# A change to a kernel

A Trainium2 kernel in raw Bass for eight cores. Each change is traced through the code before it is run; then its result is given, and at the end why.

## The inputs

From the reference program:

~~~python
kernel_name = 'mk_adj_resnorm_d2_adj_r2_579776'
_drawn_inputs = setup_inputs
def setup_inputs(seed: int=0):
    np.random.seed(seed)
    _w = jnp.asarray
    def _rec_inputs():
        import jax
        import jax.numpy as jnp
        _gk = jax.random.key(seed)
        x = 7.22e-05 + 1 * jax.random.normal(jax.random.fold_in(_gk, 1), (8, 1024, 256), jnp.float32)
        _w = (1.0 + jnp.arange(1024, dtype=jnp.float32)) ** (-0.5)
        _w = _w / _w.mean()
        _pij = jnp.clip(0.0078125 * _w[:, None] * _w[None, :], 0.0, 1.0)
        _a = jax.random.uniform(jax.random.fold_in(_gk, 2), (8, 1024, 1024)) < _pij
        _a = jnp.logical_or(_a, jnp.swapaxes(_a, -1, -2))
        _a = jnp.logical_or(_a, jnp.eye(1024, dtype=bool))
        _af = _a.astype(jnp.float32)
        _af = _af * jax.random.uniform(jax.random.fold_in(_gk, 3), (8, 1024, 1024), jnp.float32, 0.05, 1)
        adj = _af
        return (x, adj)
    x, adj = _rec_inputs()
    def _L0_gnn_setup():
        import jax, jax.numpy as jnp
        import numpy as np
        key = jax.random.key(seed)
        k1, k2, k3 = jax.random.split(key, 3)
        B, N, F, D = (8, 1024, 256, 256)
        x = jax.random.normal(k1, (B, N, F), dtype=jnp.float32)
        a = jax.random.uniform(k2, (B, N, N), dtype=jnp.float32)
        kernel = jax.random.normal(k3, (F, D), dtype=jnp.float32) * (1.0 / np.sqrt(F))
        return {'x': x, 'a': a, 'kernel': kernel}
    _L0_gnn_all = _L0_gnn_setup()
    _L0_gnn_in = {k: v for k, v in _L0_gnn_all.items() if k in ('kernel',)}
    del _L0_gnn_all
    def _L1_gnn_setup():
        import jax, jax.numpy as jnp
        import numpy as np
        EPS = 1e-06
        key = jax.random.key(seed)
        k1, k2, k3 = jax.random.split(key, 3)
        B, N, F, O = (8, 2048, 256, 256)
        x = jax.random.normal(k1, (B, N, F), dtype=jnp.float32)
        adj = jax.random.uniform(k2, (B, N, N), dtype=jnp.float32)
        W = jax.random.normal(k3, (O, 2 * F), dtype=jnp.float32) * (1.0 / np.sqrt(2 * F))
        return {'x': x, 'adj': adj, 'W': W}
    _L1_gnn_all = _L1_gnn_setup()
    _L1_gnn_in = {k: v for k, v in _L1_gnn_all.items() if k in ('W',)}
    del _L1_gnn_all
    return {'x': x, 'adj': adj, 'L0_gnn_kernel': _L0_gnn_in['kernel'], 'L1_gnn_W': _L1_gnn_in['W']}
def setup_inputs(seed=0):
    import zlib
    import numpy as np
    out = dict(_drawn_inputs(seed))
    spreads = {}
    factors = {}
    for name, (base, spread) in spreads.items():
        noise = np.random.default_rng([zlib.crc32(name.encode()), seed]).standard_normal(out[name].shape)
        drawn = base * np.exp(spread * noise) if base else spread * noise
        out[name] = jnp.asarray(drawn.astype(out[name].dtype))
    for name, factor in factors.items():
        out[name] = (out[name] * factor).astype(out[name].dtype)
    return out
~~~

## The kernel

This version passes the check below. Parts that the changes do not touch are left out, as marked.

~~~python
import concourse.bass as bass
from concourse import mybir
from contextlib import ExitStack
P = 128
def graph_layers(nc: bass.Bass, adjt: bass.AP, x: bass.AP, xt: bass.AP, k0: bass.AP, w1: bass.AP, out: bass.AP):
    fp32, fp16, bf16, u32 = mybir.dt.float32, mybir.dt.float16, mybir.dt.bfloat16, mybir.dt.uint32
    ALU = mybir.AluOpType
    ACT = mybir.ActivationFunctionType
    AX = mybir.AxisListType
    T = adjt.shape[0]
    F = x.shape[2]
    FT = F // P
    PIECES = xt.shape[0]
    PER = T // PIECES
# ... lines 15 to 24 stand in the diff
    WARM_UPS = 16
    assert T == 8 and PER == 2 and FT == 2
    OF_ADJ, OF_W, COLUMNS = [0, 1, 2, 4, 5, 6, 7, 8], 3, 9
    BATCHES = [(0, 1), (1, 1), (2, 1), (3, 2), (5, 1), (6, 1), (7, 2)]
    WA3, A67 = 3, 6
    BATCH_OF = [0, 1, 2, 3, 4, 5, 6, 6]
    ctx = ExitStack()
    with ctx:
        def sb(name, shape, dt=fp32):
            return ctx.enter_context(nc.sbuf_tensor(name, shape, dt))
        def ps(name):
            return ctx.enter_context(nc.psum_tensor(name, [P, 512], fp32))
        def sem(name):
            return ctx.enter_context(nc.semaphore(name))
        def sems(name, n):
# ... lines 40 to 46 stand in the diff
        x_in, x_up = sb("x_in", [P, T, F]), sb("x_up", [P, T, F])
# ... lines 48 to 67 stand in the diff
        agg_ps = [ps(f"agg_ps{i}") for i in range(3)]
# ... lines 69 to 75 stand in the diff
            return slice(PER * p, PER * (p + 1))
        def y_pair(p):
            return y_banks[p][:].rearrange("p (t f) -> p t f", t=PER)
        def half(h):
            return slice(h * F // 2, (h + 1) * F // 2)
        def last_bank(h):
            return agg1_ps[(T - 1 + h) % LATE]
# ... lines 83 to 97 stand in the diff
        tr_done, x1th_ready, x1tl_ready = sem("tr_done"), sem("x1th_ready"), sem("x1tl_ready")
        uz_done, u_ready, zh_ready, zl_ready = sem("uz_done"), sem("u_ready"), sem("zh_ready"), sem("zl_ready")
# ... lines 100 to 105 stand in the diff
        def _(sp):
            def load_xt(p):
# ... lines 108 to 129 stand in the diff
                sp.wait_ge(out_ready, end)
                sp.dma_start(out[:, first:end], res[:, first:end]).then_inc(stored, 16)
            sp.wait_ge(stored, 16 * len(STORES))
        @block.gpsimd
        def _(pool):
            nc.gpsimd.memset(ident[:], 0.0).then_inc(ident_zero, 1)
            pool.wait_ge(ident_zero, 1)
# ... lines 137 to 177 stand in the diff
            def project_y(p):
                pe.wait_ge(xt_loaded[p], 16)
                for t in range(PER):
                    for k in range(FT):
                        last = nc.tensor.matmul(y_pair(p)[:, t], xt_in[:, p, k, t * P:(t + 1) * P], k_in[:, k],
                                                start=(k == 0), stop=(k == FT - 1))
                last.then_inc(y_done, 1)
            def sum_rows(i):
                pe.wait_ge(abs_ready, i // PER + 1)
                for k in range(FT):
# ... lines 188 to 193 stand in the diff
                    if BATCH_OF[i] == b:
# ... lines 195 to 215 stand in the diff
            def high_y_low(i):
                for k in range(T):
                    if i == 0 and k % PER == 0:
                        pe.wait_ge(yl_ready, k // PER + 1)
                    nc.tensor.matmul(agg_ps[i % 3][:, 0:F], adj_block(adj_h, i, k), y_l[:, k], start=False, stop=False)
            def low_y_high(i):
                pe.wait_ge(adjl_ready, i + 1)
                for k in range(T):
                    last = nc.tensor.matmul(agg_ps[i % 3][:, 0:F + 1], adj_block(adj_l, i, k), y_h[:, k, 0:F + 1],
                                            start=False, stop=(k == T - 1))
                last.then_inc(agg0_done, 1)
            def aggregate1(i, first=0, end=T):
# ... lines 228 to 234 stand in the diff
                    else:
                        pe.wait_ge(v_ready, i - LATE + 1)
                for k in range(first, end):
                    if i < LATE:
                        pe.wait_ge(zl_ready, k + 1)
                    nc.tensor.matmul(bank[:, 0:F], adj_block(adj_h, i, k), z_h[:, k], start=(k == 0), stop=False)
                    nc.tensor.matmul(bank[:, 0:F], adj_block(adj_h, i, k), z_l[:, k], start=False, stop=False)
                    last = nc.tensor.matmul(bank[:, 0:F], adj_block(adj_l, i, k), z_h[:, k], start=False, stop=(k == T - 1))
                if end == T:
                    last.then_inc(agg1_done, 1)
            def aggregate1_last():
                i = T - 1
                for h in range(2):
                    bank = last_bank(h)[:, half(h)]
                    pe.wait_ge(v_ready, i + h - LATE + 1)
                    for k in range(T):
                        nc.tensor.matmul(bank, adj_block(adj_h, i, k), z_h[:, k, half(h)], start=(k == 0), stop=False)
                        nc.tensor.matmul(bank, adj_block(adj_h, i, k), z_l[:, k, half(h)], start=False, stop=False)
                        last = nc.tensor.matmul(bank, adj_block(adj_l, i, k), z_h[:, k, half(h)], start=False, stop=(k == T - 1))
                    last.then_inc(agg1_done, 1)
            def transpose_x1(i):
# ... lines 256 to 261 stand in the diff
            def project_uz(i):
                pe.wait_ge(x1tl_ready, i + 1)
# ... lines 264 to 277 stand in the diff
                nc.tensor.matmul(agg_ps[2][:, 0:2 * P], warm[:, 0:P], warm[:], start=True, stop=True)
            pe.wait_ge(k_loaded, 16)
# ... lines 280 to 300 stand in the diff
            high_y_high(1)
            high_y_low(1)
            low_y_high(1)
            sum_magnitudes(WA3)
            high_y_high(2)
# ... lines 306 to 361 stand in the diff
            def root(layer, i):
                act.wait_ge(moments_ready[layer], i + 1)
                if layer == 0:
                    act.wait_ge(eps0_ready, BATCH_OF[i] + 1)
                nc.scalar.activation(std[:, layer, i:i + 1], moments[:, layer, i, 1:2], ACT.Sqrt, bias=eps1[:] if layer else col(eps0, i),
                                     scale=1.0 if layer else 1.0 / X1_UP ** 2).then_inc(std_ready[layer], 1)
            def x1t_high(i):
# ... lines 369 to 375 stand in the diff
            def take_u(i):
                if i == 0:
                    act.wait_ge(inv_w_ready, 1)
                act.wait_ge(zl_ready, i + 1)
# ... lines 380 to 412 stand in the diff
            for i in range(T):
# ... lines 414 to 442 stand in the diff
                nc.vector.scalar_tensor_tensor(adj_l[:, i], adj_in[:, i], col(scale, OF_ADJ[i]), adj_h[:, i],
                                               ALU.mult, ALU.subtract).then_inc(adjl_ready, 1)
            def w_low():
                dve.wait_ge(wh_ready, 1)
                nc.vector.scalar_tensor_tensor(w_l[:], w_in[:], col(scale, OF_W), w_h[:], ALU.mult, ALU.subtract).then_inc(wl_ready, 1)
            def add_x(i):
                if i == 0:
                    dve.wait_ge(masked_ready, 1)
                dve.wait_ge(agg0_done, i + 1)
                dve.wait_ge(xup_ready, i + 1)
                nc.vector.scalar_tensor_tensor(pre0[:, i], agg_ps[i % 3][:, 0:F], col(masked, i), x_up[:, i], ALU.max, ALU.add).then_inc(pre0_ready, 1)
            def sums(layer, i):
                dve.wait_ge((pre0_ready, pre1_ready)[layer], i + 1)
# ... lines 456 to 460 left out
            def negate_mean(i):
                dve.wait_ge(moments_ready[0], i + 1)
                nc.vector.tensor_scalar(col(less_mean, i), moments[:, 0, i, 0:1], -1.0, None, ALU.mult).then_inc(less_ready, 1)
            def inverse_root(layer, i):
                dve.wait_ge(std_ready[layer], i + 1)
                nc.vector.reciprocal(rstd[:, layer, i:i + 1], std[:, layer, i:i + 1]).then_inc(rstd_ready[layer], 1)
            def norm1(i):
                dve.wait_ge(rstd_ready[1], i + 1)
                nc.vector.tensor_scalar(res[:, i], pre1[:, i % 2], moments[:, 1, i, 0:1], rstd[:, 1, i:i + 1], ALU.subtract, ALU.mult).then_inc(out_ready, 1)
            def keep_degree(i):
                dve.wait_ge(agg0_done, i + 1)
# ... lines 472 to 479 stand in the diff
            def norm0_first(i):
                add_x(i)
                keep_degree(i)
                sums(0, i)
                variance(0, i)
                negate_mean(i)
            def inverse_degrees():
                nc.vector.tensor_scalar(deg_q[:], col(scale, OF_W), Z_DOWN, None, ALU.mult).then_inc(deg_step, 1)
                for first, end in ((0, 3), (3, T)):
                    nc.vector.tensor_scalar(deg_least[:, first:end], scale[:, OF_ADJ[first]:OF_ADJ[end - 1] + 1], DEG_EPS, None, ALU.mult).then_inc(deg_step, 1)
                dve.wait_ge(deg_kept_ready, T)
                dve.wait_ge(deg_step, 3)
                nc.vector.tensor_tensor(deg[:], deg_kept[:], deg_least[:], ALU.max).then_inc(deg_step, 1)
                dve.wait_ge(deg_step, 4)
                nc.vector.tensor_scalar(deg_scaled[:], deg[:], deg_q[:], None, ALU.mult).then_inc(deg_step, 1)
                dve.wait_ge(deg_step, 5)
                nc.vector.reciprocal(rdeg[:], deg_scaled[:]).then_inc(rdeg_ready, 1)
            def divide(i):
# ... lines 498 to 501 left out
                nc.vector.scalar_tensor_tensor(v[:, i % 2], agg1_ps[i % LATE][:, 0:F], rdeg[:, i:i + 1], u[:, i],
                                               ALU.mult, ALU.add).then_inc(v_ready, 1)
            def residual(i):
                dve.wait_ge(v_ready, i + 1)
                nc.vector.scalar_tensor_tensor(pre1[:, i % 2], v[:, i % 2], 0.0, x1[:, i], ALU.max, ALU.add).then_inc(pre1_ready, 1)
            def divide_half(h):
                dve.wait_ge(u_ready, T)
                dve.wait_ge(agg1_done, T + h)
                nc.vector.scalar_tensor_tensor(v[:, (T - 1) % 2, half(h)], last_bank(h)[:, half(h)], rdeg[:, T - 1:T],
                                               u[:, T - 1, half(h)], ALU.mult, ALU.add).then_inc(v_ready, 1)
            def residual_half(h):
                dve.wait_ge(v_ready, T + h)
                nc.vector.scalar_tensor_tensor(pre1[:, (T - 1) % 2, half(h)], v[:, (T - 1) % 2, half(h)], 0.0, x1[:, T - 1, half(h)],
                                               ALU.max, ALU.add).then_inc(pre1_ready, 1)
# ... lines 516 to 617 stand in the diff
            sums(1, 0)
            for i in range(1, T - 2):
                divide(i)
                variance(1, i - 1)
                residual(i)
                inverse_root(1, i - 1)
                sums(1, i)
                norm1(i - 1)
            i, last = T - 2, T - 1
            variance(1, i - 1)
            inverse_root(1, i - 1)
# ... lines 629 to 635 left out
            inverse_root(1, i)
# ... lines 637 to 640 left out
            variance(1, last)
            norm1(i)
            inverse_root(1, last)
            norm1(last)
def kernel(x, adj, L0_gnn_kernel, L1_gnn_W):
    import numpy as np
    import concourse.bacc as bacc
    from concourse.bass_utils import run_bass_kernel_spmd
    x, adj, k0, w1 = (np.asarray(a) for a in (x, adj, L0_gnn_kernel, L1_gnn_W))
    B, N, F = x.shape
    T, FT = N // P, F // P
    PIECES = T // 2
    split = {
        "adjt": adj.reshape(B, T, P, T, P).transpose(0, 1, 4, 3, 2).reshape(B, T, P, T * P),
        "x": x.reshape(B, T, P, F).transpose(0, 2, 1, 3),
        "xt": x.reshape(B, PIECES, N // PIECES, FT, P).transpose(0, 1, 4, 3, 2),
    }
    shared = {
        "k0": k0.reshape(FT, P, F).transpose(1, 0, 2),
        "w1": w1.reshape(F, 2, FT, P).transpose(3, 2, 1, 0).reshape(P, FT, 2 * F),
# ... lines 661 to 665 left out
    out = nc.dram_tensor("out", (P, T, F), mybir.dt.float32, kind="ExternalOutput").ap()
    graph_layers(nc, aps["adjt"], aps["x"], aps["xt"], aps["k0"], aps["w1"], out)
    results = run_bass_kernel_spmd(nc, per_core, core_ids=list(range(B))).results
    return np.stack([r["out"].transpose(1, 0, 2).reshape(N, F) for r in results])
~~~

## The check

Each version is built for the chip and then run in the instruction-level simulator with its race detector on. The run must end, and the outputs must be finite and agree with the reference within bounds. A version can fail by a data race, a semaphore race, a deadlock, NaN or inf, wrong values, a read of memory that it has not written, or a refusal by the build. The simulator fills memory that was never written with NaN and refuses most reads of bytes that still belong to an earlier tile.

## Change 1, to the kernel above

~~~diff
--- before.py
+++ after.py
@@ -15,10 +15,10 @@
     N = T * P
     LN_EPS = 1e-5
     DEG_EPS = 1e-6
-    TOP = 2.0 ** 14
+    DOWN = 2.0 ** -13
     LEAST = 2.0 ** -20
+    LEAST_Y = 2.0 ** -10
     EXPONENT = 0x7F800000
-    Y_TOP = 2.0 ** 5
     X1_UP = 2.0 ** 11
     Z_DOWN = 2.0 ** -19
     MASKED = 2.0 ** 40
@@ -40,7 +40,8 @@
             return [sem(f"{name}{i}") for i in range(n)]
         warm = sb("warm", [P, 2 * P], fp16)
         ident = sb("ident", [P, P])
-        ones = sb("ones", [P, P], bf16)
+        ones = sb("ones", [P, 1], bf16)
+        down, least, least_y = sb("down", [P, P], bf16), sb("least", [P, 2], bf16), sb("least_y", [P, 1], bf16)
         ones_row = sb("ones_row", [1, P])
         k_in, w_in = sb("k_in", [P, FT, F]), sb("w_in", [P, FT, 2 * F])
         xt_in, xt_abs = sb("xt_in", [P, PIECES, FT, PER * P]), sb("xt_abs", [P, PIECES, FT, PER * P], bf16)
@@ -48,20 +49,20 @@
         adj_in = sb("adj_in", [P, T, N])
         adj_h, adj_l = sb("adj_h", [P, T, N], fp16), sb("adj_l", [P, T, N], fp16)
         w_h, w_l = sb("w_h", [P, FT, 2 * F], fp16), sb("w_l", [P, FT, 2 * F], fp16)
+        y = sb("y", [P, T, F])
         y_h, y_l = sb("y_h", [P, T, F + 2], fp16), sb("y_l", [P, T, F], fp16)
         z_h, z_l = sb("z_h", [P, T, F], fp16), sb("z_l", [P, T, F], fp16)
         pre0, x1 = sb("pre0", [P, T, F]), sb("x1", [P, T, F])
-        x1t_h, x1t_l = sb("x1t_h", [P, 2, FT, P], fp16), sb("x1t_l", [P, 2, FT, P], fp16)
+        x1t_h, x1t_l = sb("x1t_h", [P, T, FT, P], fp16), sb("x1t_l", [P, T, FT, P], fp16)
         u, v, pre1, res = sb("u", [P, T, F]), sb("v", [P, 2, F]), sb("pre1", [P, 2, F]), sb("res", [P, T, F])
         stats, moments = sb("stats", [P, 2, T, 6]), sb("moments", [P, 2, T, 2])
         last_stats = sb("last_stats", [P, 2, 6])
         std, rstd, less_mean = sb("std", [P, 2, T]), sb("rstd", [P, 2, T]), sb("less_mean", [P, T])
         eps1, root_first = sb("eps1", [P, 1]), sb("root_first", [P, 1])
-        k_mag, x_mags, x_mag = sb("k_mag", [P, 1]), sb("x_mags", [P, PIECES]), sb("x_mag", [P, 1])
-        k_top, k_row, x_top = sb("k_top", [1, 1]), sb("k_row", [1, P]), sb("x_top", [1, 1])
-        y_raw, y_s, masked = sb("y_raw", [P, 1]), sb("y_s", [P, 1]), sb("masked", [P, T])
+        k_mag, k_top, k_row, k_down = sb("k_mag", [P, 1]), sb("k_top", [1, 1]), sb("k_row", [1, P]), sb("k_down", [P, P], bf16)
+        x_sums, y_s, masked = sb("x_sums", [P, PIECES], bf16), sb("y_s", [P, 1]), sb("masked", [P, T])
         mag = sb("mag", [P, COLUMNS], bf16)
-        raw_inv, scale, inv_w = sb("raw_inv", [P, COLUMNS]), sb("scale", [P, COLUMNS]), sb("inv_w", [P, 1])
+        scale, inv_w = sb("scale", [P, COLUMNS]), sb("inv_w", [P, 1])
         up, eps0 = sb("up", [P, T]), sb("eps0", [P, T])
         deg, deg_least, deg_q = sb("deg", [P, T]), sb("deg_least", [P, T]), sb("deg_q", [P, 1])
         deg_kept, deg_scaled, rdeg = sb("deg_kept", [P, T]), sb("deg_scaled", [P, T]), sb("rdeg", [P, T])
@@ -69,7 +70,7 @@
         sum_ps = ps("sum_ps")
         tr_ps, uz_ps = [ps(f"tr_ps{i}") for i in range(2)], [ps(f"uz_ps{i}") for i in range(2)]
         y_banks = uz_ps + tr_ps
-        k_top_ps, x_top_ps, y_top_ps, mask_ps = agg_ps[0], agg_ps[1], sum_ps, agg_ps[2]
+        k_ps, y_sum_ps, mask_ps = agg_ps[0], agg_ps[1], agg_ps[2]
         agg1_ps = [sum_ps, agg_ps[2], agg_ps[0], agg_ps[1]]
         LATE = len(agg1_ps)
         def pair(p):
@@ -83,15 +84,15 @@
         def col(tile, c):
             return tile[:, c:c + 1]
         k_loaded, w_loaded, stored = sem("k_loaded"), sem("w_loaded"), sem("stored")
-        xt_loaded, adj_loaded, x_loaded = sems("xt_loaded", PIECES), sems("adj_loaded", T), sems("x_loaded", 2)
+        xt_loaded, adj_loaded, x_loaded = sems("xt_loaded", PIECES), sems("adj_loaded", T), sems("x_loaded", 3)
         warm_ready, ident_zero, ident_ready, consts = sem("warm_ready"), sem("ident_zero"), sem("ident_ready"), sem("consts")
         k_mag_ready, k_top_done, k_top_ready, k_row_ready = sem("k_mag_ready"), sem("k_top_done"), sem("k_top_ready"), sem("k_row_ready")
-        x_mags_ready, x_mag_ready, x_top_done, x_top_ready = sem("x_mags_ready"), sem("x_mag_ready"), sem("x_top_done"), sem("x_top_ready")
-        y_top_done, y_raw_ready, ys_ready = sem("y_top_done"), sem("y_raw_ready"), sem("ys_ready")
+        k_all_done, k_down_ready, y_sum_done, ys_ready = sem("k_all_done"), sem("k_down_ready"), sem("y_sum_done"), sem("ys_ready")
+        yf_ready = sems("yf_ready", PIECES)
         abs_ready, mask_done, masked_ready = sem("abs_ready"), sem("mask_done"), sem("masked_ready")
         mag_ready, w_mag_ready = sems("mag_ready", T), sem("w_mag_ready")
-        sum_done, raw_ready, scale_ready, up_ready = (sems(n, len(BATCHES)) for n in ("sum_done", "raw_ready", "scale_ready", "up_ready"))
-        eps0_ready, xup_ready, inv_w_ready = sem("eps0_ready"), sem("xup_ready"), sem("inv_w_ready")
+        sum_done, scale_ready = sems("sum_done", len(BATCHES)), sems("scale_ready", len(BATCHES))
+        up_ready, eps0_ready, xup_ready, inv_w_ready = sem("up_ready"), sem("eps0_ready"), sem("xup_ready"), sem("inv_w_ready")
         y_done, yh_ready, yl_ready = sem("y_done"), sem("yh_ready"), sem("yl_ready")
         adjh_ready, adjl_ready, wh_ready, wl_ready = sem("adjh_ready"), sem("adjl_ready"), sem("wh_ready"), sem("wl_ready")
         agg0_done, pre0_ready, less_ready, x1_ready = sem("agg0_done"), sem("pre0_ready"), sem("less_ready"), sem("x1_ready")
@@ -100,6 +101,8 @@
         deg_kept_ready, deg_step, rdeg_ready = sem("deg_kept_ready"), sem("deg_step"), sem("rdeg_ready")
         agg1_done, v_ready, pre1_ready, out_ready = sem("agg1_done"), sem("v_ready"), sem("pre1_ready"), sem("out_ready")
         stats_ready, moments_ready, std_ready, rstd_ready = (sems(n, 2) for n in ("stats_ready", "moments_ready", "std_ready", "rstd_ready"))
+        X_PARTS = [(0, 2), (2, 4), (4, T)]
+        X_PART_OF = [0, 0, 1, 1, 2, 2, 2, 2]
         STORES = [(0, T // 2), (T // 2, T - 2), (T - 2, T - 1), (T - 1, T)]
         block = ctx.enter_context(nc.Block())
         @block.sync
@@ -108,22 +111,22 @@
                 sp.dma_start(xt_in[:, p], xt[p]).then_inc(xt_loaded[p], 16)
             def load_adj(i):
                 sp.dma_start(adj_in[:, i], adjt[i]).then_inc(adj_loaded[i], 16)
-            def load_x(h):
-                at = slice(h * T // 2, (h + 1) * T // 2)
-                sp.dma_start(x_in[:, at], x[:, at]).then_inc(x_loaded[h], 16)
+            def load_x(part):
+                first, end = X_PARTS[part]
+                sp.dma_start(x_in[:, first:end], x[:, first:end]).then_inc(x_loaded[part], 16)
             sp.dma_start(k_in[:], k0).then_inc(k_loaded, 16)
-            for p in range(PIECES - 1):
+            for p in range(PIECES):
                 load_xt(p)
             load_adj(0)
-            load_xt(PIECES - 1)
             load_adj(1)
+            load_x(0)
             load_adj(2)
-            load_x(0)
+            sp.dma_start(w_in[:], w1).then_inc(w_loaded, 16)
             load_adj(3)
-            sp.dma_start(w_in[:], w1).then_inc(w_loaded, 16)
+            load_x(1)
             load_adj(4)
             load_adj(5)
-            load_x(1)
+            load_x(2)
             load_adj(6)
             load_adj(7)
             for first, end in STORES:
@@ -137,41 +140,47 @@
             nc.gpsimd.affine_select(out=ident[:], in_=ident[:], compare_op=ALU.not_equal, fill=1.0, base=0,
                                     pattern=[[-1, P]], channel_multiplier=1).then_inc(ident_ready, 1)
             nc.gpsimd.memset(ones_row[:], 1.0).then_inc(consts, 1)
+            nc.gpsimd.memset(eps1[:], LN_EPS * X1_UP ** 2).then_inc(consts, 1)
+            nc.gpsimd.memset(down[:], DOWN).then_inc(consts, 1)
+            nc.gpsimd.memset(least[:], LEAST / P).then_inc(consts, 1)
+            nc.gpsimd.memset(least_y[:], LEAST_Y / P).then_inc(consts, 1)
             nc.gpsimd.memset(ones[:], 1.0).then_inc(consts, 1)
             nc.gpsimd.memset(y_h[:, :, F:F + 2], 1.0).then_inc(consts, 1)
-            nc.gpsimd.memset(eps1[:], LN_EPS * X1_UP ** 2).then_inc(consts, 1)
+            def y_high(p):
+                pool.wait_ge(ys_ready, 1)
+                pool.wait_ge(yf_ready[p], 1)
+                nc.gpsimd.tensor_scalar(y_h[:, pair(p), 0:F], y[:, pair(p)], y_s[:], 1.0, ALU.mult, ALU.mult).then_inc(yh_ready, 1)
             def adj_high(i):
                 pool.wait_ge(scale_ready[BATCH_OF[i]], 1)
                 nc.gpsimd.tensor_scalar(adj_h[:, i], adj_in[:, i], col(scale, OF_ADJ[i]), 1.0, ALU.mult, ALU.mult).then_inc(adjh_ready, 1)
             def x_scaled(i):
-                pool.wait_ge(x_loaded[i * 2 // T], 16)
-                pool.wait_ge(up_ready[BATCH_OF[i]], 1)
+                nc.gpsimd.tensor_scalar(col(up, i), col(scale, OF_ADJ[i]), y_s[:], 1.0, ALU.mult, ALU.mult).then_inc(up_ready, 1)
+                pool.wait_ge(x_loaded[X_PART_OF[i]], 16)
+                pool.wait_ge(up_ready, i + 1)
                 nc.gpsimd.tensor_scalar(x_up[:, i], x_in[:, i], col(up, i), 1.0, ALU.mult, ALU.mult).then_inc(xup_ready, 1)
+                nc.gpsimd.tensor_scalar(col(eps0, i), col(up, i), col(up, i), LN_EPS / X1_UP ** 2, ALU.mult, ALU.mult).then_inc(eps0_ready, 1)
             def norm0(i):
                 pool.wait_ge(rstd_ready[0], i + 1)
                 pool.wait_ge(less_ready, i + 1)
                 nc.gpsimd.tensor_scalar(x1[:, i], pre0[:, i], col(less_mean, i), rstd[:, 0, i:i + 1], ALU.add, ALU.mult).then_inc(x1_ready, 1)
-            for i in range(3):
+            y_high(0)
+            y_high(1)
+            adj_high(0)
+            y_high(2)
+            y_high(3)
+            x_scaled(0)
+            adj_high(1)
+            x_scaled(1)
+            for i in range(2, T - 2):
                 adj_high(i)
-            x_scaled(0)
-            x_scaled(1)
-            adj_high(3)
-            x_scaled(2)
-            norm0(0)
-            x_scaled(3)
-            adj_high(4)
-            norm0(1)
-            adj_high(5)
-            norm0(2)
-            x_scaled(4)
-            adj_high(6)
-            norm0(3)
-            x_scaled(5)
-            adj_high(7)
-            norm0(4)
-            x_scaled(6)
-            x_scaled(7)
-            for i in range(5, T):
+                x_scaled(i)
+                norm0(i - 2)
+            adj_high(T - 2)
+            adj_high(T - 1)
+            x_scaled(T - 2)
+            norm0(T - 4)
+            x_scaled(T - 1)
+            for i in range(T - 3, T):
                 norm0(i)
         @block.tensor
         def _(pe):
@@ -188,6 +197,9 @@
                     last = nc.tensor.matmul(mask_ps[:, i:i + 1], xt_abs[:, i // PER, k, i % PER * P:(i % PER + 1) * P], ones[:, 0:1],
                                             start=(k == 0), stop=(k == FT - 1))
                 last.then_inc(mask_done, 1)
+            def sum_x(p):
+                pe.wait_ge(abs_ready, p + 1)
+                nc.tensor.matmul(y_sum_ps[:, 0:1], k_down[:], x_sums[:, p:p + 1], start=(p == 0), stop=False)
             def sum_magnitudes(b):
                 first, count = BATCHES[b]
                 for i in range(T):
@@ -195,21 +207,21 @@
                         pe.wait_ge(mag_ready[i], 1)
                 if b == WA3:
                     pe.wait_ge(w_mag_ready, 1)
-                if b == 0:
-                    pe.wait_ge(y_raw_ready, 1)
-                else:
-                    pe.wait_ge(raw_ready[b - 1], 1)
-                nc.tensor.matmul(sum_ps[:, first:first + count], ones[:], mag[:, first:first + count], start=True, stop=True).then_inc(sum_done[b], 1)
+                if b > 0:
+                    pe.wait_ge(scale_ready[b - 1], 1)
+                nc.tensor.matmul(sum_ps[:, first:first + count], down[:], mag[:, first:first + count], start=True, stop=False)
+                nc.tensor.matmul(sum_ps[:, first:first + count], down[:], least[:, 0:count], start=False, stop=True).then_inc(sum_done[b], 1)
             def adj_block(part, i, k):
                 return part[:, i, k * P:(k + 1) * P]
-            def high_y_high(i):
-                pe.wait_ge(adjh_ready, i + 1)
-                if i == 2:
-                    pe.wait_ge(masked_ready, 1)
-                if i >= 3:
-                    pe.wait_ge(pre0_ready, i - 2)
-                    pe.wait_ge(deg_kept_ready, i - 2)
-                for k in range(T):
+            def high_y_high(i, first=0, end=T):
+                if first == 0:
+                    pe.wait_ge(adjh_ready, i + 1)
+                    if i == 2:
+                        pe.wait_ge(masked_ready, 1)
+                    if i >= 3:
+                        pe.wait_ge(pre0_ready, i - 2)
+                        pe.wait_ge(deg_kept_ready, i - 2)
+                for k in range(first, end):
                     if i == 0 and k % PER == 0:
                         pe.wait_ge(yh_ready, k // PER + 1)
                     nc.tensor.matmul(agg_ps[i % 3][:, 0:F + 1], adj_block(adj_h, i, k), y_h[:, k, 0:F + 1], start=(k == 0), stop=False)
@@ -228,7 +240,7 @@
                 bank = agg1_ps[i % LATE]
                 if first == 0:
                     if i == 0:
-                        pe.wait_ge(raw_ready[A67], 1)
+                        pe.wait_ge(scale_ready[A67], 1)
                     elif i < LATE:
                         pe.wait_ge(pre0_ready, i + 5)
                         pe.wait_ge(deg_kept_ready, i + 5)
@@ -256,6 +268,8 @@
                 pe.wait_ge(x1_ready, i + 1)
                 if i >= 2:
                     pe.wait_ge(x1tl_ready, i - 1)
+                else:
+                    pe.wait_ge(yf_ready[2 + i], 1)
                 for k in range(FT):
                     last = nc.tensor.transpose(tr_ps[i % 2][:, k * P:(k + 1) * P], x1[:, i, k * P:(k + 1) * P], ident[:])
                 last.then_inc(tr_done, 1)
@@ -264,14 +278,16 @@
                 if i >= 2:
                     pe.wait_ge(u_ready, i - 1)
                     pe.wait_ge(zl_ready, i - 1)
+                else:
+                    pe.wait_ge(yf_ready[i], 1)
                 pe.wait_ge(wh_ready, 1)
                 for k in range(FT):
-                    nc.tensor.matmul(uz_ps[i % 2][:], x1t_h[:, i % 2, k], w_h[:, k], start=(k == 0), stop=False)
-                    nc.tensor.matmul(uz_ps[i % 2][:], x1t_l[:, i % 2, k], w_h[:, k], start=False, stop=False)
+                    nc.tensor.matmul(uz_ps[i % 2][:], x1t_h[:, i, k], w_h[:, k], start=(k == 0), stop=False)
+                    nc.tensor.matmul(uz_ps[i % 2][:], x1t_l[:, i, k], w_h[:, k], start=False, stop=False)
                 if i == 0:
                     pe.wait_ge(wl_ready, 1)
                 for k in range(FT):
-                    last = nc.tensor.matmul(uz_ps[i % 2][:], x1t_h[:, i % 2, k], w_l[:, k], start=False, stop=(k == FT - 1))
+                    last = nc.tensor.matmul(uz_ps[i % 2][:], x1t_h[:, i, k], w_l[:, k], start=False, stop=(k == FT - 1))
                 last.then_inc(uz_done, 1)
             pe.wait_ge(warm_ready, 1)
             for _ in range(WARM_UPS):
@@ -280,21 +296,23 @@
             project_y(0)
             pe.wait_ge(ident_ready, 1)
             pe.wait_ge(k_mag_ready, 1)
-            nc.tensor.transpose(k_top_ps[0:1, 0:P], k_mag[:], ident[:]).then_inc(k_top_done, 1)
+            nc.tensor.transpose(k_ps[0:1, 0:P], k_mag[:], ident[:]).then_inc(k_top_done, 1)
             project_y(1)
+            pe.wait_ge(consts, 7)
+            pe.wait_ge(k_row_ready, 1)
+            nc.tensor.matmul(k_ps[:, P:2 * P], ones_row[:], k_row[:], start=True, stop=True).then_inc(k_all_done, 1)
             project_y(2)
+            pe.wait_ge(k_down_ready, 1)
+            for p in range(PIECES):
+                sum_x(p)
+            nc.tensor.matmul(y_sum_ps[:, 0:1], down[:], least_y[:], start=False, stop=True).then_inc(y_sum_done, 1)
             project_y(3)
-            pe.wait_ge(x_mag_ready, 1)
-            nc.tensor.transpose(x_top_ps[0:1, 0:P], x_mag[:], ident[:]).then_inc(x_top_done, 1)
-            pe.wait_ge(consts, 4)
             for i in range(T):
                 sum_rows(i)
-            pe.wait_ge(k_row_ready, 1)
-            pe.wait_ge(x_top_ready, 1)
-            nc.tensor.matmul(y_top_ps[:, 0:1], k_row[:], x_top[:], start=True, stop=True).then_inc(y_top_done, 1)
             sum_magnitudes(0)
-            high_y_high(0)
+            high_y_high(0, 0, PER)
             sum_magnitudes(1)
+            high_y_high(0, PER, T)
             high_y_low(0)
             low_y_high(0)
             sum_magnitudes(2)
@@ -306,56 +324,47 @@
             high_y_low(2)
             transpose_x1(0)
             low_y_high(2)
-            sum_magnitudes(4)
-            high_y_high(3)
-            project_uz(0)
-            high_y_low(3)
-            transpose_x1(1)
-            low_y_high(3)
-            sum_magnitudes(5)
-            high_y_high(4)
-            project_uz(1)
-            high_y_low(4)
-            transpose_x1(2)
-            low_y_high(4)
-            sum_magnitudes(A67)
-            for i in range(5, T):
+            for i in range(3, T):
+                if i + 1 <= A67:
+                    sum_magnitudes(i + 1)
                 high_y_high(i)
                 project_uz(i - 3)
                 high_y_low(i)
                 transpose_x1(i - 2)
                 low_y_high(i)
+            aggregate1(0, 0, 5)
             project_uz(T - 3)
             transpose_x1(T - 2)
-            aggregate1(0, 0, 5)
+            aggregate1(1, 0, 5)
             project_uz(T - 2)
             transpose_x1(T - 1)
-            aggregate1(1, 0, 6)
-            aggregate1(0, 5, 6)
+            aggregate1(0, 5, 7)
+            aggregate1(1, 5, 7)
             project_uz(T - 1)
-            aggregate1(2, 0, 6)
-            aggregate1(3, 0, 6)
-            for k in range(T - 2, T):
-                for i in range(2):
-                    aggregate1(i, k, k + 1)
-            aggregate1(2, T - 2, T)
-            aggregate1(3, T - 2, T)
-            for i in range(4, T - 1):
+            aggregate1(2, 0, 7)
+            aggregate1(3, 0, 7)
+            for i in range(LATE):
+                aggregate1(i, T - 1, T)
+            for i in range(LATE, T - 1):
                 aggregate1(i)
             aggregate1_last()
         @block.scalar
         def _(act):
             def abs_x(p):
                 act.wait_ge(xt_loaded[p], 16)
-                nc.scalar.activation(xt_abs[:, p], xt_in[:, p], ACT.Abs).then_inc(abs_ready, 1)
+                with nc.allow_low_precision("a bound from above that only sets a power of two"):
+                    nc.scalar.activation(xt_abs[:, p], xt_in[:, p], ACT.Abs, accum_out=x_sums[:, p:p + 1]).then_inc(abs_ready, 1)
             def abs_adj(i):
                 act.wait_ge(adj_loaded[i], 16)
                 with nc.allow_low_precision("a bound from above that only sets a power of two"):
                     nc.scalar.activation(adj_l[:, i].bitcast(bf16), adj_in[:, i], ACT.Abs, accum_out=col(mag, OF_ADJ[i])).then_inc(mag_ready[i], 1)
-            def y_high(p):
-                act.wait_ge(ys_ready, 1)
+            def abs_w():
+                act.wait_ge(w_loaded, 16)
+                with nc.allow_low_precision("a bound from above that only sets a power of two"):
+                    nc.scalar.activation(w_l[:].bitcast(bf16), w_in[:], ACT.Abs, accum_out=col(mag, OF_W)).then_inc(w_mag_ready, 1)
+            def keep_y(p):
                 act.wait_ge(y_done, p + 1)
-                nc.scalar.activation(y_h[:, pair(p), 0:F], y_pair(p), ACT.Copy, scale=y_s[:]).then_inc(yh_ready, 1)
+                nc.scalar.activation(y[:, pair(p)], y_pair(p), ACT.Copy).then_inc(yf_ready[p], 1)
             def w_high():
                 act.wait_ge(scale_ready[WA3], 1)
                 nc.scalar.activation(w_h[:], w_in[:], ACT.Copy, scale=col(scale, OF_W)).then_inc(wh_ready, 1)
@@ -369,7 +378,7 @@
                 act.wait_ge(tr_done, i + 1)
                 if i >= 2:
                     act.wait_ge(uz_done, i - 1)
-                nc.scalar.activation(x1t_h[:, i % 2].rearrange("p k m -> p (k m)"), tr_ps[i % 2][:, 0:F], ACT.Copy).then_inc(x1th_ready, 1)
+                nc.scalar.activation(x1t_h[:, i].rearrange("p k m -> p (k m)"), tr_ps[i % 2][:, 0:F], ACT.Copy).then_inc(x1th_ready, 1)
             def take_z(i):
                 act.wait_ge(uz_done, i + 1)
                 nc.scalar.activation(z_h[:, i], uz_ps[i % 2][:, F:2 * F], ACT.Copy, scale=Z_DOWN).then_inc(zh_ready, 1)
@@ -380,33 +389,36 @@
                 nc.scalar.activation(u[:, i], uz_ps[i % 2][:, 0:F], ACT.Copy, scale=inv_w[:]).then_inc(u_ready, 1)
             act.wait_ge(consts, 4)
             nc.scalar.activation(root_first[:], eps1[:], ACT.Sqrt)
-            for p in range(PIECES - 1):
-                abs_x(p)
+            abs_x(0)
+            abs_x(1)
+            keep_y(0)
+            abs_x(2)
+            abs_x(3)
             abs_adj(0)
-            abs_x(PIECES - 1)
-            for p in range(PIECES):
-                y_high(p)
+            abs_adj(1)
             abs_adj(2)
+            abs_w()
             abs_adj(3)
-            abs_adj(4)
             root(0, 0)
             w_high()
+            abs_adj(4)
             x1t_high(0)
-            abs_adj(5)
             root(0, 1)
-            x1t_high(1)
-            take_z(0)
-            abs_adj(6)
-            root(0, 2)
-            x1t_high(2)
-            take_u(0)
-            take_z(1)
-            abs_adj(7)
             for i in range(3, T):
-                root(0, i)
-                x1t_high(i)
-                take_u(i - 2)
-                take_z(i - 1)
+                root(0, i - 1)
+                if i <= 4:
+                    abs_adj(i + 2)
+                take_z(i - 3)
+                x1t_high(i - 2)
+                take_u(i - 3)
+                if i == 4:
+                    abs_adj(7)
+            root(0, T - 1)
+            take_z(T - 3)
+            x1t_high(T - 2)
+            take_u(T - 3)
+            take_z(T - 2)
+            x1t_high(T - 1)
             take_u(T - 2)
             take_z(T - 1)
             take_u(T - 1)
@@ -414,29 +426,17 @@
                 root(1, i)
         @block.vector
         def _(dve):
-            def raw_inverse(b):
+            def set_scale(b):
                 first, count = BATCHES[b]
                 dve.wait_ge(sum_done[b], 1)
-                nc.vector.tensor_scalar(raw_inv[:, first:first + count].bitcast(u32), sum_ps[:, first:first + count].bitcast(u32), EXPONENT, EXPONENT,
-                                        ALU.bitwise_and, ALU.bitwise_xor).then_inc(raw_ready[b], 1)
-            def bounded(b):
-                first, count = BATCHES[b]
-                dve.wait_ge(raw_ready[b], 1)
-                nc.vector.tensor_scalar(scale[:, first:first + count], raw_inv[:, first:first + count], 2.0 / LEAST, TOP / 2, ALU.min, ALU.mult).then_inc(scale_ready[b], 1)
-            def scaled_up(b):
-                tiles = [i for i in range(T) if BATCH_OF[i] == b]
-                first, end = tiles[0], tiles[-1] + 1
-                dve.wait_ge(scale_ready[b], 1)
-                nc.vector.tensor_scalar(up[:, first:end], scale[:, OF_ADJ[first]:OF_ADJ[end - 1] + 1], y_s[:], None, ALU.mult).then_inc(up_ready[b], 1)
-            def eps_up(b):
-                tiles = [i for i in range(T) if BATCH_OF[i] == b]
-                first, end = tiles[0], tiles[-1] + 1
-                dve.wait_ge(up_ready[b], 1)
-                nc.vector.scalar_tensor_tensor(eps0[:, first:end], up[:, first:end], LN_EPS / X1_UP ** 2, up[:, first:end],
-                                               ALU.mult, ALU.mult).then_inc(eps0_ready, 1)
+                nc.vector.tensor_scalar(scale[:, first:first + count].bitcast(u32), sum_ps[:, first:first + count].bitcast(u32), EXPONENT, EXPONENT,
+                                        ALU.bitwise_and, ALU.bitwise_xor).then_inc(scale_ready[b], 1)
+            def keep_y(p):
+                dve.wait_ge(y_done, p + 1)
+                nc.vector.tensor_copy(y[:, pair(p)], y_pair(p)).then_inc(yf_ready[p], 1)
             def y_low(p):
                 dve.wait_ge(yh_ready, p + 1)
-                nc.vector.scalar_tensor_tensor(y_l[:, pair(p)], y_pair(p), y_s[:], y_h[:, pair(p), 0:F],
+                nc.vector.scalar_tensor_tensor(y_l[:, pair(p)], y[:, pair(p)], y_s[:], y_h[:, pair(p), 0:F],
                                                ALU.mult, ALU.subtract).then_inc(yl_ready, 1)
             def adj_low(i):
                 dve.wait_ge(adjh_ready, i + 1)
@@ -472,8 +472,8 @@
                 nc.vector.tensor_copy(deg_kept[:, i:i + 1], agg_ps[i % 3][:, F:F + 1]).then_inc(deg_kept_ready, 1)
             def x1t_low(i):
                 dve.wait_ge(x1th_ready, i + 1)
-                nc.vector.tensor_tensor(x1t_l[:, i % 2].rearrange("p k m -> p (k m)"), tr_ps[i % 2][:, 0:F],
-                                        x1t_h[:, i % 2].rearrange("p k m -> p (k m)"), ALU.subtract).then_inc(x1tl_ready, 1)
+                nc.vector.tensor_tensor(x1t_l[:, i].rearrange("p k m -> p (k m)"), tr_ps[i % 2][:, 0:F],
+                                        x1t_h[:, i].rearrange("p k m -> p (k m)"), ALU.subtract).then_inc(x1tl_ready, 1)
             def z_low(i):
                 dve.wait_ge(zh_ready, i + 1)
                 nc.vector.scalar_tensor_tensor(z_l[:, i], uz_ps[i % 2][:, F:2 * F], Z_DOWN, z_h[:, i], ALU.mult, ALU.subtract).then_inc(zl_ready, 1)
@@ -516,102 +516,59 @@
             def sums_half(h):
                 dve.wait_ge(pre1_ready, T + h)
                 nc.vector.bn_stats(last_stats[:, h], pre1[:, (T - 1) % 2, half(h)]).then_inc(stats_ready[1], 1)
-            def largest_x(p):
-                dve.wait_ge(xt_loaded[p], 16)
-                nc.vector.tensor_reduce(x_mags[:, p:p + 1], xt_in[:, p], AX.XY, ALU.max, apply_absolute_value=True).then_inc(x_mags_ready, 1)
             nc.vector.memset(warm[:], 0.0).then_inc(warm_ready, 1)
             dve.wait_ge(k_loaded, 16)
             nc.vector.tensor_reduce(k_mag[:], k_in[:], AX.XY, ALU.max, apply_absolute_value=True).then_inc(k_mag_ready, 1)
-            largest_x(0)
-            largest_x(1)
             dve.wait_ge(k_top_done, 1)
-            nc.vector.tensor_reduce(k_top[:], k_top_ps[0:1, 0:P], AX.X, ALU.max).then_inc(k_top_ready, 1)
+            nc.vector.tensor_reduce(k_top[:], k_ps[0:1, 0:P], AX.X, ALU.max).then_inc(k_top_ready, 1)
             dve.wait_ge(k_top_ready, 1)
             dve.wait_ge(consts, 1)
             nc.vector.tensor_scalar(k_row[:], ones_row[:], k_top[:], None, ALU.mult).then_inc(k_row_ready, 1)
-            largest_x(2)
-            largest_x(3)
-            dve.wait_ge(x_mags_ready, PIECES)
-            nc.vector.tensor_reduce(x_mag[:], x_mags[:], AX.X, ALU.max).then_inc(x_mag_ready, 1)
-            dve.wait_ge(x_top_done, 1)
-            nc.vector.tensor_reduce(x_top[:], x_top_ps[0:1, 0:P], AX.X, ALU.max).then_inc(x_top_ready, 1)
-            dve.wait_ge(y_top_done, 1)
-            nc.vector.tensor_scalar(y_raw[:].bitcast(u32), y_top_ps[:, 0:1].bitcast(u32), EXPONENT, EXPONENT,
-                                    ALU.bitwise_and, ALU.bitwise_xor).then_inc(y_raw_ready, 1)
-            dve.wait_ge(y_raw_ready, 1)
-            nc.vector.tensor_scalar(y_s[:], y_raw[:], 2.0 / LEAST, Y_TOP, ALU.min, ALU.mult).then_inc(ys_ready, 1)
-            raw_inverse(0)
-            bounded(0)
-            dve.wait_ge(adj_loaded[1], 16)
-            with nc.allow_low_precision("a bound from above that only sets a power of two"):
-                nc.vector.tensor_reduce(col(mag, OF_ADJ[1]), adj_in[:, 1], AX.X, ALU.max, apply_absolute_value=True).then_inc(mag_ready[1], 1)
+            dve.wait_ge(k_all_done, 1)
+            nc.vector.tensor_scalar(k_down[:], k_ps[:, P:2 * P], DOWN, None, ALU.mult).then_inc(k_down_ready, 1)
+            keep_y(1)
+            keep_y(2)
+            dve.wait_ge(y_sum_done, 1)
+            nc.vector.tensor_scalar(y_s[:].bitcast(u32), y_sum_ps[:, 0:1].bitcast(u32), EXPONENT, EXPONENT,
+                                    ALU.bitwise_and, ALU.bitwise_xor).then_inc(ys_ready, 1)
             y_low(0)
+            set_scale(0)
+            keep_y(3)
             y_low(1)
-            raw_inverse(1)
-            bounded(1)
+            dve.wait_ge(mask_done, T)
+            nc.vector.tensor_scalar(masked[:], mask_ps[:, 0:T], 0.0, MASKED, ALU.is_le, ALU.mult).then_inc(masked_ready, 1)
+            adj_low(0)
+            set_scale(1)
             y_low(2)
             y_low(3)
-            adj_low(0)
-            dve.wait_ge(mask_done, T)
-            nc.vector.tensor_scalar(masked[:], mask_ps[:, 0:T], 0.0, MASKED, ALU.is_le, ALU.mult).then_inc(masked_ready, 1)
-            dve.wait_ge(ys_ready, 1)
-            scaled_up(0)
-            scaled_up(1)
-            eps_up(0)
-            eps_up(1)
-            raw_inverse(2)
-            bounded(2)
             adj_low(1)
-            scaled_up(2)
-            eps_up(2)
+            set_scale(2)
             norm0_first(0)
-            dve.wait_ge(w_loaded, 16)
-            with nc.allow_low_precision("a bound from above that only sets a power of two"):
-                nc.vector.tensor_reduce(col(mag, OF_W), w_in[:], AX.XY, ALU.max, apply_absolute_value=True).then_inc(w_mag_ready, 1)
             adj_low(2)
+            set_scale(WA3)
             inverse_root(0, 0)
-            raw_inverse(WA3)
-            bounded(WA3)
             norm0_first(1)
-            scaled_up(WA3)
-            eps_up(WA3)
-            inverse_root(0, 1)
-            adj_low(3)
-            x1t_low(0)
             w_low()
             nc.vector.reciprocal(inv_w[:], col(scale, OF_W)).then_inc(inv_w_ready, 1)
-            raw_inverse(4)
-            bounded(4)
-            norm0_first(2)
-            scaled_up(4)
-            eps_up(4)
-            inverse_root(0, 2)
-            x1t_low(1)
-            z_low(0)
-            adj_low(4)
-            raw_inverse(5)
-            bounded(5)
-            norm0_first(3)
-            scaled_up(5)
-            eps_up(5)
-            inverse_root(0, 3)
-            x1t_low(2)
-            z_low(1)
-            adj_low(5)
-            raw_inverse(A67)
-            bounded(A67)
-            scaled_up(A67)
-            eps_up(A67)
-            for i in range(4, T):
-                norm0_first(i)
-                if i + 2 < T:
-                    adj_low(i + 2)
-                inverse_root(0, i)
-                x1t_low(i - 1)
-                z_low(i - 2)
+            x1t_low(0)
+            adj_low(3)
+            inverse_root(0, 1)
+            for i in range(3, T):
+                if i + 1 <= A67:
+                    set_scale(i + 1)
+                norm0_first(i - 1)
+                if i + 1 < T:
+                    adj_low(i + 1)
+                inverse_root(0, i - 1)
+                z_low(i - 3)
+                x1t_low(i - 2)
+            norm0_first(T - 1)
+            inverse_root(0, T - 1)
+            z_low(T - 3)
+            x1t_low(T - 2)
+            inverse_degrees()
+            z_low(T - 2)
             x1t_low(T - 1)
-            z_low(T - 2)
-            inverse_degrees()
             z_low(T - 1)
             divide(0)
             residual(0)
~~~

### Trace

1. Hunks in order.
   - Constants: DOWN 2^-13 and LEAST_Y replace TOP and Y_TOP.
   - Tiles: `down`, `least`, `least_y`, `y`, `k_down`, `x_sums` are new. `x1t_h/l` go from 2 to 8 slots. `raw_inv` and the x maxima go.
   - PSUM names: `k_ps`, `y_sum_ps`, `mask_ps` are agg_ps[0], [1], [2].
   - Semaphores: `yf_ready`, `k_all_done`, `k_down_ready`, `y_sum_done` are new; `up_ready` is now single; `x_loaded` has three.
   - SP: new load order, x in three parts.
   - Pool: seven consts, `y_high`, `up` and `eps0` move here, new order.
   - PE: `sum_x`, two-matmul magnitude sums, split `high_y_high(0)`, new aggregate1 splits.
   - ACT: `accum_out` for x, `abs_w`, `keep_y(0)`, reordered loop.
   - DVE: `set_scale`, `keep_y`, reordered loop.

2. Constants. Pool increments `consts` in order ones_row 1, eps1 2, down 3, least 4, least_y 5, ones 6, y_h 7. ACT waits 4 before reading `eps1` (2nd); DVE waits 1 for `ones_row`; PE waits 7 before its first use of any of them. Only Pool increments, and its queue is FIFO by the Trainium skill on PSUM. Covered.

3. k path. The transpose writes agg_ps[0] columns 0:128. DVE reads row 0 after `k_top_done` and gives `k_row_ready`, on which PE waits before the matmul into columns 128:256 of the same bank. DVE reads after `k_all_done`; PE waits `k_down_ready` before `sum_x`. In between PE writes only y banks. No collision.

4. y sum. `sum_x(p)` waits `abs_ready` p+1, starts at p=0, and the `least_y` matmul closes it. No other start falls in agg_ps[1] in between, so the has_written bits survive. DVE reads after `y_sum_done`. Is the bank reused by `high_y_high(1)` before that read? Before it PE has met `yh_ready`, and Pool's `y_high` waits `ys_ready`. Ordered.

5. y banks. pair 0 is uz_ps[0], 1 is uz_ps[1], 2 and 3 are tr_ps. The old y_low read PSUM; now `keep_y` copies, ACT pair 0 and DVE pairs 1 to 3. transpose_x1(0) and (1) wait `yf_ready[2]`, `[3]`; project_uz(0) and (1) wait `yf_ready[0]`, `[1]`. Each `y` slice is written before `y_high(p)` waits for it, and y_low waits `yh_ready`.

6. Sums into sum_ps. Batch b waits `scale_ready[b-1]`, so DVE's read has ended before the next start clears bits (not data). The second matmul adds in the same columns. aggregate1(0) waits `scale_ready[A67]`. `w_l` and `adj_l` serve as bf16 dumps; the real low parts come after mag, sum, scale and high. Closed.

7. Values. EXPONENT xor gives exponent 255−e.
   - y: each of 128 partitions holds about 400 per piece; 4 pieces, times k max about 0.28, times 2^-13, is about 7, so y_s = 2^-1. In general |y| is below the sum, so scaled y stays under 2^14.
   - adj: tile sums of some thousands give scales near 8, with entries below 2^14.
   - W: 131072 entries at about 0.035 give 4600·2^-13 = 0.56, so scale 4. w_h is about 0.17; w_l resolves to about 2^-25, a relative 2^-22.
   - z: 2^11·4·2^-19 = 2^-6; z_l resolves near 2^-25, relative about 2^-19. Fine.
   - The degree factor `deg_q` = scale_w·Z_DOWN still matches v, and `inv_w` matches u. `least` keeps a zero sum from giving exponent 255.

8. `eps0`. ACT's root still waits `eps0_ready` at BATCH_OF[i]+1, but Pool now increments once a tile. For i=0..6 that is i+1. For i=7 it is 7, while tile 7 is increment 8. Can root(0,7) read an unwritten column? `moments_ready` gives xup_ready 8, and eps0(7) is issued after that x_up. But Pool runs x_scaled(7), then norm0(5). ACT, before root(0,7), has run x1t_high(5), which waits tr_done 6; transpose_x1(5) waits x1_ready 6, norm0(5)'s increment. Each Q7 core starts an instruction after finishing its share of the earlier one, and norm0(5) completes when all cores are done, so eps0(7) has landed. The chain closes it, though the named wait does not.

9. Pool same-engine reads. `up` is written, then `wait_ge(up_ready, i + 1)`, then x_up and eps0 read it. `scale` was waited for by adj_high(i), which precedes x_scaled(i) for every i (6 and 7 included); `y_s` by y_high. X_PART_OF gives 0,0,1,1,2,2,2,2, matching X_PARTS.

10. Start of the schedule. Pool y_high(0), y_high(1), adj_high(0), y_high(2), y_high(3). y_high(3) needs DVE keep_y(3), after y_low(0) and set_scale(0); the latter needs mag 0 only. PE high_y_high(0,0,2) needs yh 1, and sum_magnitudes(1) needs scale 0. adj_low(0) needs adjh 1. No cycle. set_scale(WA3) follows adj_low(2); PE's sum(3) follows tile 1, and ACT abs_w precedes root(0,0). norm0(0) then gets rstd 1.

11. Middle, i=5. PE sum(6) needs mag 6, 7: ACT emitted both at i=4. High(5) needs adjh 6, pre0 3. project_uz(2) needs x1tl 3 (DVE i=4). transpose(3) needs x1 4: Pool norm0(3) after x_scaled(5), rstd 4 from DVE i=4. DVE adj_low(6) needs adj_high(6), issued after norm0(3); satisfied. ACT take_z(2) needs uz 3, x1t_high(3) tr 4, take_u(2) zl 3, with DVE z_low before x1t_low. Consistent.

12. End. PE aggregate1(0,0,5) needs zl 5, from z_low(4) at DVE i=7. aggregate1(1,0,5) waits pre0 6; its bank agg_ps[2] last held tile 5. Tiles 2 and 3 wait 7 and 8 for banks 0 and 1. transpose(7) needs x1 8. aggregate1(0,5,7) needs zl 7: take_z(6), then z_low(6), before x1t_low(7). project_uz(7) needs x1tl 8, u 6, zl 6. take_u waits zl, so ACT and DVE do not read one uz bank together. Each bank sees one start at k=0 and a stop at k=7.

13. Space. Growth is 8 KiB for y and 6 KiB for x1t; the large tiles come to about 171 KiB a partition, well below 208.

14. Operands. `accum_out` in bf16 stands inside allow_low_precision; matmul pairs are bf16 with bf16 or fp32 with fp32; Pool touches SBUF only; the bitwise op is on u32 words. The riskiest access is eps0 column 7, held by norm0(5) → x1_ready 6 → tr_done 6 ahead of root(0,7). The forecast is that the run ends with correct values.

Verdict before the run: it passes the check (chance of passing: 82 in 100).

### Result

The version passed the check.

## Why change 1 passed

A near version deadlocked:

~~~text
DeadlockException: Deadlock detected!
simulate(): machine quiescent with 12 timeline(s) still parked — deadlock:
  Core 0: DVE waits for ACT, ACT waits for DVE.
  Core 0: DVE is stuck at I-1114 (Reciprocal, kernel.py:473): std_ready0 (Sem193) is 2 and must be >= 3. ACT I-940 (Activation, kernel.py:375) would add 1, but comes 3 instructions after I-935, where ACT is stuck; 5 more instructions would add to it.
  Core 0: ACT is stuck at I-935 (Activation, kernel.py:389): zl_ready (Sem181) is 0 and must be >= 1. DVE I-1116 (TensorScalarPtr, kernel.py:486) would add 1, but comes 1 instruction after I-1114, where DVE is stuck; 7 more instructions would add to it.
[cut]
~~~

From that version to this one:

~~~diff
--- before.py
+++ after.py
@@ -405,20 +405,13 @@
             x1t_high(0)
             root(0, 1)
-            abs_adj(5)
-            take_z(0)
-            x1t_high(1)
-            take_u(0)
-            abs_adj(6)
-            root(0, 2)
-            abs_adj(7)
-            take_z(1)
-            root(0, 3)
-            x1t_high(2)
-            take_u(1)
-            for i in range(5, T):
+            for i in range(3, T):
                 root(0, i - 1)
+                if i <= 4:
+                    abs_adj(i + 2)
                 take_z(i - 3)
                 x1t_high(i - 2)
                 take_u(i - 3)
+                if i == 4:
+                    abs_adj(7)
             root(0, T - 1)
             take_z(T - 3)
~~~

The code decides this case: ACT and DVE each issue in order, so a wait holds everything behind it. The easiest place to break is ACT's first loop trip. `take_u(0)` waits `zl_ready` 1, which only `z_low(0)` gives. In DVE's trip i=3, `z_low(i - 3)` stands behind `inverse_root(0, i - 1)`, which is `inverse_root(0, 2)` and waits for `std_ready[0]` to reach 3. That third increment is ACT's `root(0, 2)`.

The version keeps `root(0, i - 1)` as the first line of ACT's loop, ahead of `take_u(i - 3)`. The same order holds each trip, up to `root(0, 6)` before `take_u(4)`. After the loop, `root(0, T - 1)` precedes `take_u(T - 3)`, as DVE's `inverse_root(0, T - 1)` precedes `z_low(T - 3)`.

The near version issued `take_u(0)`, then `abs_adj(6)`, then `root(0, 2)`. Its message shows exactly this cycle: ACT is stuck at I-935 with `zl_ready` 0 of 1. DVE is stuck at I-1114, a Reciprocal, with `std_ready0` 2 of 3. The missing root, I-940, lies behind I-935, and the missing `z_low`, I-1116, lies behind I-1114. The lines that differ move that root in front.

The trace in hindsight. The forecast was right, but the trace missed the edge that the near run exposes. Step 11 says "Consistent" after checking `take_u(2)` against `zl_ready` 3. It does not test that `z_low` stands behind `inverse_root`, which needs ACT's root first.

Step 7 is false at "scaled y stays under 2^14". The `least` and `least_y` terms aside, a sum already multiplied by `DOWN` that lies in [2^e, 2^(e+1)) gets scale 2^(1-e), so with `DOWN` 2^-13 the bound is 2^15, still within fp16. Its "tile sums of some thousands" and "scales near 8" for adj fit only tile 0. By estimate, mean row degree is about 17 and sums fall to about 600, giving 16 or 32 from tile 1 on. Step 14's list of matmul pairs is incomplete: it holds for the bounds, but the warm-up, `project_uz` and both aggregations pair fp16 with fp16.

Step 8's chain for eps0 column 7 recounts correctly, and the detector's pass agrees. No chip run was made.

To carry over. When a change reorders two in-order engine queues that feed each other, check, for each wait in one queue, that everything ahead of its producer in the other queue depends only on instructions issued before that wait; here `root(0, 2)` had to precede `take_u(0)`.
